# A change to a kernel

A Trainium2 kernel in raw Bass. Each change is traced through the code before it is run; then its result is given, and at the end why.

## The inputs

From the reference program:

~~~python
kernel_name = 'mk_adaln_d1_jaxref_r8_784c1a'
~~~

The reference program's inputs, by name, type and shape:

~~~text
L0_attn_x: float32 [4, 512, 128]
L0_attn_Wq: float32 [128, 128]
L0_attn_Wk: float32 [128, 128]
L0_attn_Wv: float32 [128, 128]
L0_attn_Wg: float32 [128, 128]
L0_attn_Wo: float32 [128, 128]
L0_attn_gn_w: float32 [128]
L0_attn_gn_b: float32 [128]
L0_ffn_W1: float32 [8, 128, 256]
L0_ffn_b1: float32 [8, 256]
L0_ffn_W3: float32 [8, 128, 256]
L0_ffn_b3: float32 [8, 256]
L0_ffn_W2: float32 [8, 256, 128]
L0_ffn_b2: float32 [8, 128]
L0_ffn_Wg: float32 [128, 8]
L0_ffn_bg: float32 [8]
L0_ffn_Wf: float32 [128, 128]
L0_ffn_bf: float32 [128]
L0_c: float32 [4, 128]
L0_wmod: float32 [128, 768]
~~~

## The kernel

This version passes the check below. Parts that the changes do not touch are left out, as marked.

~~~python
from contextlib import ExitStack
import numpy as np
import concourse.bass as bass
from concourse import mybir
F32 = mybir.dt.float32
F32R = mybir.dt.float32r
ALU = mybir.AluOpType
ACT = mybir.ActivationFunctionType
AX = mybir.AxisListType
P = 128
NB = 4
S = 512
C = S // P
D = 128
H = 16
DH = D // H
NE = 8
HID = 256
KB = HID // P
EPS = 1e-5
TOPK = 2
U = NE * KB
WK, WKR, WQ, WQR, WG, WV = range(6)
SA, CA, SB, CB = range(4)
GA, GB = range(2)
def shape_constants():
# ... lines 27 to 30 left out
    cos = np.tile(np.cos(emb).T, (H, 1)).astype(np.float32)
    sin = np.tile((np.sin(emb) * sign).T, (H, 1)).astype(np.float32)
# ... lines 33 to 37 left out
        same = row_head[:, None] == row_head[None, :]
        gather[:, dv, :] = same * ((row_dim[None, :] == dv) - 1.0 / DH) * scale
    mean = (row_head[:, None] == np.arange(H)[None, :]) / DH
    ident = np.eye(P)
    later = np.tile((np.arange(NE)[None, :] > np.arange(NE)[:, None]).reshape(1, -1), (P, 1))
    parts = [ident, cos, sin, mean, gamma, later, gather.reshape(D, -1)]
    return np.ascontiguousarray(np.concatenate(parts, axis=1), dtype=np.float32)
CONST_WIDTHS = [P, S, S, H, 1, NE * NE, DH * D]
CONST_AT = [sum(CONST_WIDTHS[:i]) for i in range(len(CONST_WIDTHS) + 1)]
def build(nc, x, w_att, wo_t, gn, w1, b1_t, w3, b3_t, w2, b2, wg, bg, wf, bf, c_t, wmod, consts, out):
    with ExitStack() as ctx:
        def sb(name, *shape, dt=F32):
            return ctx.enter_context(nc.sbuf_tensor(name, [P, *shape], dt))
        def sem(name):
            return ctx.enter_context(nc.semaphore(name))
        cst = sb("cst", CONST_AT[-1])
        ident, cos, sin, mean16, gamma, later, gather = [cst[:, a:b] for a, b in zip(CONST_AT, CONST_AT[1:])]
        gather = gather.rearrange("p (v d) -> p v d", v=DH)
        later = later.rearrange("p (i j) -> p i j", i=NE)
        wat = sb("wat", 6, D)
        wat_hi = sb("wat_hi", 6, D, dt=F32R)
        wat_lo = sb("wat_lo", 6, D, dt=F32R)
        wv_hi = sb("wv_hi", DH, H, DH, dt=F32R)
        wv_lo = sb("wv_lo", DH, H, DH, dt=F32R)
        wo_sb = sb("wo_sb", D)
        gn_sb = sb("gn_sb", 2)
        w13 = sb("w13", 2, NE, HID)
        w13_hi = sb("w13_hi", 2, NE, HID, dt=F32R)
        w13_lo = sb("w13_lo", 2, NE, HID, dt=F32R)
        b13 = sb("b13", 2, U)
        w2_sb = sb("w2_sb", U, D)
        b2_sb = sb("b2_sb", D)
        wg_sb = sb("wg_sb", NE)
        bg_bc = sb("bg_bc", NE)
        wf_sb = sb("wf_sb", D)
        bf_bc = sb("bf_bc", D)
        ct_sb = sb("ct_sb", NB)
        wmod_sb = sb("wmod_sb", 6, D)
        sct = sb("sct", NB)
        mod = sb("mod", 4, NB)
        gcol = sb("gcol", 5, 2, NB)
        gmod = sb("gmod", 2, NB, D)
# ... lines 80 to 105 left out
        x2 = sb("x2", 2, C, D)
        x2f = sb("x2f", 2, C, D)
# ... lines 108 to 114 left out
        prob = sb("prob", 2, C, NE)
        cmp = sb("cmp", 5, C, NE, NE)
        rank = sb("rank", C, NE)
        gw = sb("gw", 2, C, NE)
        gw_t = sb("gw_t", S)
        stage = w13[:].rearrange("p w e h -> p (w e h)").rearrange("p (n s) -> p n s", s=S)
        h1b, hu, hs = stage[:, 0:2], stage[:, 2:4], stage[:, 4:8]
        yg = sb("yg", 2, C, D)
        acc = sb("acc", 2, C, D)
        mix_t = sb("mix_t", S)
        ffg = sb("ffg", C, D)
        g_rep = acc
        ps = ctx.enter_context(nc.psum_tensor("ps", [P, 8, S], F32))
        H1, H3, Y, O, V, M = [ps[:, 0, :], ps[:, 1, :]], [ps[:, 2, :], ps[:, 3, :]], ps[:, 4, :], ps[:, 5, :], ps[:, 6, :], ps[:, 7, :]
        def tiled(ap):
            return ap.rearrange("p (c d) -> p c d", c=C)
        def tile(ap, c):
            return ap[:, c * P:(c + 1) * P]
        def by_head(w):
            return w[:, WV].bitcast(F32).rearrange("p (h v) -> p h v", h=H).unsqueeze(3).to_broadcast([P, H, DH, DH])
        x_in = [sem(f"x_in{b}") for b in range(NB)]
        wat_in, cst_in, gather_in, ct_in, mod_in, w13_in, w2_in, small_in = map(sem, ["wat_in", "cst_in", "gather_in", "ct_in", "mod_in", "w13_in", "w2_in", "small_in"])
# ... lines 137 to 140 left out
        wat_hi_ready, wat_lo_ready, w13_hi_ready, w13_lo_ready = map(sem, ["wat_hi_ready", "wat_lo_ready", "w13_hi_ready", "w13_lo_ready"])
# ... lines 142 to 149 left out
        osb_ready, osq_ready, var_ps, gsd_ready, grs_ready, grsbc_ready, grst_ps = map(sem, [
            "osb_ready", "osq_ready", "var_ps", "gsd_ready", "grs_ready", "grsbc_ready", "grst_ps"])
        z1_ready, z3_ready, wo_ps, att_ready, x2_ready, x2f_ready = map(sem, [
            "z1_ready", "z3_ready", "wo_ps", "att_ready", "x2_ready", "x2f_ready"])
        x2t_ps, h2_ready, h2_hi_ready, h2_lo_ready = map(sem, ["x2t_ps", "h2_ready", "h2_hi_ready", "h2_lo_ready"])
        lg_ps, lg_steps, exp_ready, ahead_ready, gw_ready, gwt_ps, gwt_ready, b2_ps, acc_set = map(sem, [
            "lg_ps", "lg_steps", "exp_ready", "ahead_ready", "gw_ready", "gwt_ps", "gwt_ready", "b2_ps", "acc_set"])
        h1_ps, h3_ps, h1b_ready, hu_ready, hs_ready, y_ps, yg_ready, acc_step = map(sem, [
            "h1_ps", "h3_ps", "h1b_ready", "hu_ready", "hs_ready", "y_ps", "yg_ready", "acc_step"])
        mixt_ps, mixt_ready, ff_ps, ffg_ready, res_ready, stored = map(sem, [
            "mixt_ps", "mixt_ready", "ff_ps", "ffg_ready", "res_ready", "stored"])
        LN1, NRM1, HT, PK, PQ, PG, DV0 = -2, -1, 0, 1, 2, 3, 4
        SQ = DV0 + DH + 1
        VAR, RSD, RST, WO, NRM2, LN2, LOG, TOP, RANK, GWT, B2 = [SQ + i for i in (1, 2, 6, 7, 8, 9, 10, 11, 12, 13, 14)]
        BACK = [U * b - LOG for b in range(NB)]
        FRONT = [BACK[0] + RST - RSD - 1, -12, BACK[2], BACK[3]]
        MIXT, FF = U + 5, U + 6
        DOWN = 3
        SLOTS = range(FRONT[0] + LN1, NB * U + FF - U + 1)
        ON_VECTOR = 3
        SPLIT_HI = FRONT[0] + PG
        SPLIT_LO = [FRONT[0] + PG] * ON_VECTOR + [FRONT[0] + DV0+8 + 1 * i for i in range(NE - ON_VECTOR)]
        def at(g, s):
            base = FRONT if s < RST else BACK
            return base.index(g - s) if g - s in base else None
        def closing(g, s):
            b, r = divmod(g - s, U)
            return b if r == 0 and 0 <= b < NB else None
        BANK = {"H10": H1[0], "H11": H1[1], "H30": H3[0], "H31": H3[1], "Y": Y, "O": O, "V": V, "M": M}
        K_BANKS, Q_BANKS = (("H10", "H11"), ("M", "V")), (("H30", "H31"), ("M", "V"))
        AHEAD = 2
        def v_bank(b, v):
            return "Y" if b < AHEAD and v % 2 else "V"
        def each_pair(b):
            pr = prob[:, b % 2]
            return pr.unsqueeze(2).to_broadcast([P, C, NE, NE]), pr.unsqueeze(3).to_broadcast([P, C, NE, NE])
        block = ctx.enter_context(nc.Block())
        @block.sync
        def _(sp):
            sp.dma_start(xs[:, 0], x[0].rearrange("(c p) d -> p c d", p=P)).then_inc(x_in[0], 16)
            sp.dma_start(wat[:], w_att).then_inc(wat_in, 16)
            sp.dma_start(cst[:, :CONST_AT[-2]], consts[:, :CONST_AT[-2]]).then_inc(cst_in, 16)
            sp.dma_start(gather, consts[:, CONST_AT[-2]:].rearrange("p (v d) -> p v d", v=DH)).then_inc(gather_in, 16)
            for dst, src in enumerate((w1, w3)):
                sp.dma_start(w13[:, dst], src.rearrange("e d h -> d e h")).then_inc(w13_in, 16)
            for b in range(1, NB):
                sp.dma_start(xs[:, b], x[b].rearrange("(c p) d -> p c d", p=P)).then_inc(x_in[b], 16)
            sp.dma_start(wo_sb[:], wo_t).then_inc(small_in, 16)
            sp.dma_start(gn_sb[:], gn).then_inc(small_in, 16)
            sp.dma_start(wg_sb[:], wg).then_inc(small_in, 16)
            sp.dma_start(bg_bc[:], bg.to_broadcast([P, NE])).then_inc(small_in, 16)
            sp.dma_start(b2_sb[0:NE, :], b2).then_inc(small_in, 16)
            sp.dma_start(wf_sb[:], wf).then_inc(small_in, 16)
            sp.dma_start(bf_bc[:], bf.to_broadcast([P, D])).then_inc(small_in, 16)
            sp.dma_start(b13[:, 0], b1_t).then_inc(small_in, 16)
            sp.dma_start(b13[:, 1], b3_t).then_inc(small_in, 16)
            sp.dma_start(w2_sb[:], w2.rearrange("e (k p) d -> p (e k) d", p=P)).then_inc(w2_in, 16)
            for b in range(NB):
                sp.wait_ge(res_ready, b + 1)
                sp.dma_start(out[b].rearrange("(c p) d -> p c d", p=P), x2f[:, b % 2]).then_inc(stored, 16)
            sp.wait_ge(stored, 16 * NB)
        SMALL = 9 * 16
        LG = 9
        LNC = 2 * C + 1
        @block.tensor
        def _(pe):
            reader = {}
            def take(bank):
                if bank in reader:
                    pe.wait_ge(*reader.pop(bank))
            def split3(dst, w_hi, w_lo, m_hi, m_lo):
                nc.tensor.matmul(dst, w_hi, m_hi, start=True, stop=False)
                nc.tensor.matmul(dst, w_hi, m_lo, start=False, stop=False)
                return nc.tensor.matmul(dst, w_lo, m_hi, start=False, stop=True)
            pe.wait_ge(mod_in, 16)
            pe.wait_ge(sct_ready, 1)
            for i, j in ((SA, 0), (CA, 1), (SB, 3), (CB, 4), (4 + GA, 2), (4 + GB, 5)):
                mm = nc.tensor.matmul(M[:, i * NB:(i + 1) * NB], wmod_sb[:, j, :], sct[:], start=True, stop=True)
            mm.then_inc(mod_ps, 1)
            reader["M"] = (mod_ready, 3)
            def project(bank, w, b):
                return split3(bank, wat_hi[:, w], wat_lo[:, w], h_hi[:, b % 2], h_lo[:, b % 2])
            def gate_rows(name, j):
                take(name)
                for row in range(NB):
                    mm = nc.tensor.matmul(tile(BANK[name], row), g_rep[:, j, row, :], ident, start=True, stop=True)
                mm.then_inc(gmod_ps, 1)
                reader[name] = (gmod_ready, j + 1)
            for g in SLOTS:
# ... lines 239 to 276 left out
                if (b := at(g, WO)) is not None:
# ... lines 278 to 281 left out
                    for c in range(C):
                        mm = nc.tensor.matmul(tile(M, c), tile(z3, c), wo_sb[:], start=True, stop=True)
                    mm.then_inc(wo_ps, 1)
                    reader["M"] = (att_ready, b + 1)
                if (b := at(g, LN2)) is not None:
                    pe.wait_ge(xn_ready[1], C * (b + 1))
                    take("M")
                    for c in range(C):
                        mm = nc.tensor.transpose(tile(M, c), xn[:, 1, c, :], ident)
                    mm.then_inc(x2t_ps, 1)
                    reader["M"] = (h2_ready, b + 1)
                if (b := at(g, LOG)) is not None:
                    pe.wait_ge(h2_ready, b + 1)
                    take("M")
                    for c in range(C):
                        mm = nc.tensor.matmul(M[:, c * NE:(c + 1) * NE], tile(h2_t, c), wg_sb[:], start=True, stop=True)
                    mm.then_inc(lg_ps, 1)
                    reader["M"] = (lg_steps, LG * b + 1)
                if (b := at(g, GWT)) is not None:
                    pe.wait_ge(gw_ready, b + 1)
                    take("M")
                    for c in range(C):
                        mm = nc.tensor.transpose(tile(M[0:NE], c), gw[:, b % 2, c, :], ident)
                    mm.then_inc(gwt_ps, 1)
                    reader["M"] = (gwt_ready, b + 1)
                if (b := at(g, B2)) is not None:
                    pe.wait_ge(gwt_ready, b + 1)
                    take("M")
                    for c in range(C):
                        mm = nc.tensor.matmul(tile(M, c), tile(gw_t[0:NE], c), b2_sb[0:NE, :], start=True, stop=True)
                    mm.then_inc(b2_ps, 1)
                    reader["M"] = (acc_set, b + 1)
                if (b := closing(g, MIXT)) is not None:
                    pe.wait_ge(acc_step, NE * (b + 1))
                    take("M")
                    for c in range(C):
                        mm = nc.tensor.transpose(tile(M, c), acc[:, b % 2, c, :], ident)
                    mm.then_inc(mixt_ps, 1)
                    reader["M"] = (mixt_ready, b + 1)
                if (b := closing(g, FF)) is not None:
                    pe.wait_ge(mixt_ready, b + 1)
                    take("M")
                    for c in range(C):
                        mm = nc.tensor.matmul(tile(M, c), tile(mix_t, c), wf_sb[:], start=True, stop=True)
                    mm.then_inc(ff_ps, 1)
                    reader["M"] = (ffg_ready, b + 1)
                if (b := at(g, PG)) is not None:
                    take("V")
                    project(V, WG, b).then_inc(g_ps, 1)
                    reader["V"] = (gate_ready, b + 1)
                for v in range(DH + 2):
                    if (b := at(g, DV0 + v)) is not None:
                        if v < DH:
                            name = v_bank(b, v)
                            take(name)
                            rep = [w[:, v].rearrange("p h d -> p (h d)") for w in (wv_hi, wv_lo)]
                            if b == 0 and v == 0:
                                pe.wait_ge(wv_ready, 2)
                            split3(BANK[name], rep[0], rep[1], h_hi[:, b % 2], h_lo[:, b % 2]).then_inc(v_ps, 1)
                            reader[name] = (kv_ready, DH * b + v + 1)
                        if b == 0 and v == 1:
                            gate_rows("M", GB)
                        if v >= 2:
# ... lines 345 to 349 left out
                            pe.wait_ge(qs_ready, n + 1)
                            nc.tensor.matmul(O, gather[:, v - 2, :], qs[:, n % 3], start=(v == 2), stop=(v == DH + 1)).then_inc(o_step, 1)
                            if v == DH + 1:
                                reader["O"] = (osb_ready, b + 1)
                if 0 <= g < NB * U:
# ... lines 355 to 359 left out
                    if g == 0:
                        pe.wait_ge(w13_hi_ready, NE)
                        pe.wait_ge(w13_lo_ready, NE)
                    if g < 2:
# ... lines 364 to 366 left out
                    hid = slice(k * P, (k + 1) * P)
                    split3(H1[g % 2], w13_hi[:, 0, e, hid], w13_lo[:, 0, e, hid], h2_hi[:, b % 2], h2_lo[:, b % 2]).then_inc(h1_ps, 1)
                    if g < 2:
                        take(f"H3{g}")
                    else:
                        pe.wait_ge(hu_ready, g - 1)
                    split3(H3[g % 2], w13_hi[:, 1, e, hid], w13_lo[:, 1, e, hid], h2_hi[:, b % 2], h2_lo[:, b % 2]).then_inc(h3_ps, 1)
                if g >= DOWN and (g - DOWN) % KB == 0 and (ex := (g - DOWN) // KB) < NB * NE:
                    pe.wait_ge(hs_ready, KB * ex + KB)
                    if ex == 0:
                        pe.wait_ge(w2_in, 16)
                        take("Y")
                    else:
                        pe.wait_ge(yg_ready, ex)
                    for c in range(C):
                        for k in range(KB):
                            mm = nc.tensor.matmul(tile(Y, c), tile(hs[:, (KB * ex + k) % 4], c), w2_sb[:, (ex % NE) * KB + k, :],
                                                  start=(k == 0), stop=(k == KB - 1))
                    mm.then_inc(y_ps, 1)
        @block.vector
        def _(dve):
            def over(ap):
                return ap.unsqueeze(2).to_broadcast([P, C, NE])
            def token_stats(src, b, which):
                chain, st, mo = ln_chain[which], stats[:, b % 2, which], mv[:, b % 2, which]
                for c in range(C):
                    nc.vector.bn_stats(st[:, c, :], src[:, c, :]).then_inc(chain, 1)
                for c in range(C):
                    dve.wait_ge(chain, LNC * b + c + 1)
                    nc.vector.bn_aggr(mo[:, c, :], st[:, c, :]).then_inc(chain, 1)
            def normalise(src, b, which):
                chain, mo, r = ln_chain[which], mv[:, b % 2, which], rstd[:, b % 2, which]
                dve.wait_ge(sd_ready[which], b + 1)
                nc.vector.reciprocal(r, sd[:, b % 2, which]).then_inc(chain, 1)
                dve.wait_ge(chain, LNC * (b + 1))
                for c in range(C):
                    nc.vector.tensor_scalar(xn[:, which, c, :], src[:, c, :], mo[:, c, 0:1], r[:, c:c + 1],
                                            ALU.subtract, ALU.mult).then_inc(xn_ready[which], 1)
            nc.vector.memset(eps[:], EPS).then_inc(eps_set, 1)
            for g in SLOTS:
                if 1 <= g < NB * U + 1:
                    n = g - 1
                    if n == 0:
                        dve.wait_ge(small_in, SMALL)
                    dve.wait_ge(h3_ps, n + 1)
                    dve.wait_ge(h1b_ready, n + 1)
                    if n >= 2:
                        dve.wait_ge(hs_ready, n - 1)
                    nc.vector.scalar_tensor_tensor(hu[:, n % 2], H3[n % 2], b13[:, 1, n % U:n % U + 1], h1b[:, n % 2],
                                                   ALU.add, ALU.mult).then_inc(hu_ready, 1)
                if g > DOWN and (g - DOWN - 1) % KB == 0 and (ex := (g - DOWN - 1) // KB) < NB * NE:
                    b, e = divmod(ex, NE)
                    dve.wait_ge(y_ps, ex + 1)
                    if e == 0:
                        dve.wait_ge(gw_ready, b + 1)
                    if ex >= 2:
                        dve.wait_ge(acc_step, ex - 1)
                    nc.vector.tensor_tensor(yg[:, ex % 2], tiled(Y), gw[:, b % 2, :, e:e + 1].to_broadcast([P, C, D]), ALU.mult).then_inc(yg_ready, 1)
                if (b := at(g, HT)) is not None:
                    if b == 0:
                        dve.wait_ge(mod_ready, 2)
                    dve.wait_ge(xt_ps, b + 1)
                    nc.vector.tensor_scalar(h_t[:], M, mod[:, CA, b:b + 1], mod[:, SA, b:b + 1], ALU.mult, ALU.add).then_inc(h_ready, 1)
                    dve.wait_ge(h_ready, b + 1)
                    if b >= 2:
                        dve.wait_ge(v_ps, DH * (b - 1))
                    nc.vector.tensor_copy(h_hi[:, b % 2], h_t[:]).then_inc(h_hi_ready, 1)
                    dve.wait_ge(h_hi_ready, b + 1)
                    nc.vector.tensor_tensor(h_lo[:, b % 2], h_t[:], h_hi[:, b % 2].bitcast(F32), ALU.subtract).then_inc(h_lo_ready, 1)
                for step, names, done, read, used, part in ((PK, K_BANKS, k_ps, rope_k, khat_ready, 0), (PQ, Q_BANKS, q_ps, rope_q, qhat_ready, 2)):
                    if (b := at(g, step)) is not None:
# ... lines 438 to 441 left out
                        for i, tab in enumerate((cos, sin)):
                            dve.wait_ge(done, 2 * b + i + 1)
                            nc.vector.tensor_tensor(rope[:, part + i], BANK[names[b >= AHEAD][i]], tab, ALU.mult).then_inc(read, 1)
                if at(g, VAR) == 0:
                    dve.wait_ge(small_in, SMALL)
                for e in range(ON_VECTOR):
                    if g == SPLIT_LO[e]:
                        dve.wait_ge(w13_hi_ready, e + 1)
                        nc.vector.tensor_tensor(w13_lo[:, :, e], w13[:, :, e], w13_hi[:, :, e].bitcast(F32), ALU.subtract).then_inc(w13_lo_ready, 1)
                if (b := at(g, RST)) is not None:
                    dve.wait_ge(grst_ps, b + 1)
                    dve.wait_ge(osb_ready, b + 1)
                    nc.vector.tensor_tensor(z1[:], M, o_sb[:], ALU.mult).then_inc(z1_ready, 1)
                    dve.wait_ge(z1_ready, b + 1)
                    dve.wait_ge(gate_ready, b + 1)
# ... lines 457 to 459 left out
                if (b := at(g, WO)) is not None:
                    dve.wait_ge(wo_ps, b + 1)
                    dve.wait_ge(gmod_ready, 2)
                    nc.vector.tensor_tensor(att[:], tiled(M), gmod[:, GA, b:b + 1, :].to_broadcast([P, C, D]), ALU.mult).then_inc(att_ready, 1)
                    dve.wait_ge(att_ready, b + 1)
                    if b >= 2:
                        dve.wait_ge(x2f_ready, b - 1)
                    nc.vector.tensor_tensor(x2[:, b % 2], att[:], xs[:, b], ALU.add).then_inc(x2_ready, 1)
                    dve.wait_ge(x2_ready, b + 1)
                    token_stats(x2[:, b % 2], b, 1)
                if (b := at(g, LN2)) is not None:
                    dve.wait_ge(x2t_ps, b + 1)
                    if b >= 1:
                        dve.wait_ge(lg_ps, b)
                    nc.vector.tensor_scalar(h2_t[:], M, mod[:, CB, b:b + 1], mod[:, SB, b:b + 1], ALU.mult, ALU.add).then_inc(h2_ready, 1)
                    dve.wait_ge(h2_ready, b + 1)
                    if b >= 2:
# ... lines 477 to 480 left out
                if (b := at(g, LOG)) is not None:
                    k = LG * b
                    dve.wait_ge(lg_ps, b + 1)
                    nc.vector.tensor_tensor(lg[:, 0], M[:, 0:C * NE].rearrange("p (c e) -> p c e", c=C),
                                            bg_bc[:].unsqueeze(1).to_broadcast([P, C, NE]), ALU.add).then_inc(lg_steps, 1)
                    dve.wait_ge(lg_steps, k + 1)
                    nc.vector.tensor_reduce(lmax[:], lg[:, 0], AX.X, ALU.max).then_inc(lg_steps, 1)
                    dve.wait_ge(lg_steps, k + 2)
                    nc.vector.tensor_tensor(lg[:, 1], lg[:, 0], over(lmax[:]), ALU.subtract).then_inc(lg_steps, 1)
                if (b := at(g, B2)) is not None:
                    dve.wait_ge(b2_ps, b + 1)
                    if b >= 2:
                        dve.wait_ge(mixt_ps, b - 1)
                    nc.vector.tensor_copy(acc[:, b % 2], tiled(M)).then_inc(acc_set, 1)
                if (b := closing(g, FF)) is not None:
                    dve.wait_ge(ff_ps, b + 1)
                    nc.vector.tensor_tensor(ffg[:], tiled(M), gmod[:, GB, b:b + 1, :].to_broadcast([P, C, D]), ALU.mult).then_inc(ffg_ready, 1)
                    dve.wait_ge(ffg_ready, b + 1)
                    dve.wait_ge(x2f_ready, b + 1)
                    nc.vector.tensor_tensor(x2f[:, b % 2], ffg[:], x2f[:, b % 2], ALU.add).then_inc(res_ready, 1)
                if (b := at(g, NRM2)) is not None:
                    if b >= 1:
                        dve.wait_ge(x2t_ps, b)
                    normalise(x2[:, b % 2], b, 1)
                for v in range(DH):
                    if (b := at(g, DV0 + v)) is not None:
                        n = DH * b + v
                        dve.wait_ge(v_ps, n + 1)
                        if v == 0:
                            dve.wait_ge(khat_ready, b + 1)
                        if n >= 2:
                            dve.wait_ge(state_ready, n - 1)
                        nc.vector.tensor_tensor(kv[:, n % 2], BANK[v_bank(b, v)], khat[:, b % 2], ALU.mult).then_inc(kv_ready, 1)
                        dve.wait_ge(kv_ready, n + 1)
                        if n >= 3:
                            dve.wait_ge(qs_ready, n - 2)
                        nc.vector.tensor_tensor_scan(state[:, n % 3], gamma.to_broadcast([P, S]), kv[:, n % 2], 0.0,
                                                     ALU.mult, ALU.add).then_inc(state_ready, 1)
                if (b := at(g, LN1)) is not None:
                    dve.wait_ge(x_in[b], 16)
                    token_stats(xs[:, b], b, 0)
                if (b := at(g, NRM1)) is not None:
# ... lines 523 to 525 left out
                    if b == 0:
# ... lines 527 to 529 left out
                        m_ps = M[:, 0:6 * NB].rearrange("p (i b) -> p i b", i=6)
                        nc.vector.tensor_scalar(mod[:, 0::2], m_ps[:, 0:4:2], 0.0, None, ALU.add).then_inc(mod_ready, 1)
                        nc.vector.tensor_scalar(mod[:, 1::2], m_ps[:, 1:4:2], 1.0, None, ALU.add).then_inc(mod_ready, 1)
                        nc.vector.tensor_scalar(gcol[:, 0], m_ps[:, 4:6], 0.0, None, ALU.add).then_inc(mod_ready, 1)
                        dve.wait_ge(mod_ready, 3)
# ... lines 535 to 571 left out
        def _(act):
# ... lines 573 to 576 left out
            def deviation(b, which):
                act.wait_ge(ln_chain[which], LNC * b + 2 * C)
                nc.scalar.activation(sd[:, b % 2, which], mv[:, b % 2, which, :, 1], ACT.Sqrt, bias=eps[:]).then_inc(sd_ready[which], 1)
            for g in SLOTS:
# ... lines 581 to 586 left out
                if (b := at(g, TOP)) is not None:
                    act.wait_ge(lg_steps, LG * b + 3)
                    nc.scalar.activation(lg[:, 2], lg[:, 1], ACT.Exp).then_inc(exp_ready, 1)
                if 1 <= g < NB * U + 1:
                    n = g - 1
                    if n == 0:
                        act.wait_ge(small_in, SMALL)
                    act.wait_ge(h1_ps, n + 1)
                    if n >= 2:
                        act.wait_ge(hu_ready, n - 1)
                    nc.scalar.activation(h1b[:, n % 2], H1[n % 2], ACT.Identity, bias=b13[:, 0, n % U:n % U + 1]).then_inc(h1b_ready, 1)
                if 2 <= g < NB * U + 2:
                    n = g - 2
                    act.wait_ge(hu_ready, n + 1)
                    if n >= 4:
                        act.wait_ge(y_ps, (n - 4) // KB + 1)
                    nc.scalar.activation(hs[:, n % 4], hu[:, n % 2], ACT.Silu).then_inc(hs_ready, 1)
                if g == FRONT[0] + NRM1:
                    act.wait_ge(wat_in, 16)
                    nc.scalar.activation(wat_hi[:], wat[:], ACT.Copy).then_inc(wat_hi_ready, 1)
                    act.wait_ge(wat_hi_ready, 1)
                    nc.scalar.activation(wv_hi[:].rearrange("p v h k -> p h v k"), by_head(wat_hi), ACT.Copy).then_inc(wv_ready, 1)
                if g == FRONT[0] + HT:
                    act.wait_ge(gcol_steps, 4)
                    nc.scalar.activation(g_rep[:], gcol[:, 4].unsqueeze(3).to_broadcast([P, 2, NB, P]), ACT.Copy).then_inc(grep_ready, 1)
                for step, j, bank in ((PK, GA, O), (DV0 + 1, GB, M)):
                    if at(g, step) == 0:
                        act.wait_ge(gmod_ps, j + 1)
                        nc.scalar.activation(gmod[:, j], tiled(bank), ACT.Copy).then_inc(gmod_ready, 1)
                if g == SPLIT_HI:
                    act.wait_ge(w13_in, 32)
                    for e in range(NE):
                        nc.scalar.activation(w13_hi[:, :, e], w13[:, :, e], ACT.Copy).then_inc(w13_hi_ready, 1)
                if (b := at(g, PG)) is not None:
                    act.wait_ge(g_ps, b + 1)
                    if b >= 2:
                        act.wait_ge(z3_ready, b - 1)
                    nc.scalar.activation(gate[:, b % 2], V, ACT.Silu).then_inc(gate_ready, 1)
                if (b := at(g, SQ)) is not None:
                    if b == 0:
                        act.wait_ge(small_in, SMALL)
                    act.wait_ge(o_step, DH * (b + 1))
                    if b >= 1:
                        act.wait_ge(z1_ready, b)
                        act.wait_ge(var_ps, b)
                    nc.scalar.activation(o_sq[:], O, ACT.Square).then_inc(osq_ready, 1)
                    nc.scalar.activation(o_sb[:], O, ACT.Copy, scale=gn_sb[:, 0:1]).then_inc(osb_ready, 1)
                if (b := at(g, VAR)) is not None:
                    act.wait_ge(var_ps, b + 1)
                    if b >= 1:
                        act.wait_ge(grs_ready, b)
                    nc.scalar.activation(gsd[:], M[:, 0:C * H], ACT.Sqrt, bias=eps[:]).then_inc(gsd_ready, 1)
                if (b := at(g, GWT)) is not None:
                    act.wait_ge(gwt_ps, b + 1)
                    if b >= 1:
                        act.wait_ge(b2_ps, b)
                    nc.scalar.activation(gw_t[0:NE], M[0:NE], ACT.Copy).then_inc(gwt_ready, 1)
                if (b := closing(g, MIXT)) is not None:
                    act.wait_ge(mixt_ps, b + 1)
                    if b >= 1:
                        act.wait_ge(ff_ps, b)
                    nc.scalar.activation(mix_t[:], M, ACT.Copy).then_inc(mixt_ready, 1)
        @block.gpsimd
        def _(pool):
            for g in SLOTS:
                if (b := at(g, PK)) is not None:
                    pool.wait_ge(rope_k, 2 * b + 2)
                    if b >= 2:
                        pool.wait_ge(kv_ready, DH * (b - 1))
                    nc.gpsimd.tensor_tensor(khat[:, b % 2], rope[:, 0], rope[:, 1], ALU.add).then_inc(khat_ready, 1)
                if g == FRONT[0] + PK:
                    pool.wait_ge(wat_lo_ready, 1)
                    nc.gpsimd.tensor_scalar(wv_lo[:].rearrange("p v h k -> p h v k"), by_head(wat_lo), 1.0, 0.0, ALU.mult, ALU.add).then_inc(wv_ready, 1)
                if (b := at(g, PQ)) is not None:
                    pool.wait_ge(rope_q, 2 * b + 2)
                    nc.gpsimd.tensor_tensor(qhat[:, b % 2], rope[:, 2], rope[:, 3], ALU.add).then_inc(qhat_ready, 1)
                for v in range(1, DH + 1):
                    if (b := at(g, DV0 + v)) is not None:
                        n = DH * b + v - 1
                        pool.wait_ge(state_ready, n + 1)
                        if v == 1:
                            pool.wait_ge(qhat_ready, b + 1)
                        if n >= 3:
                            pool.wait_ge(o_step, n - 2)
                        nc.gpsimd.tensor_tensor(qs[:, n % 3], state[:, n % 3], qhat[:, b % 2], ALU.mult).then_inc(qs_ready, 1)
                for e in range(ON_VECTOR, NE):
                    if g == SPLIT_LO[e]:
                        pool.wait_ge(w13_hi_ready, e + 1)
                        nc.gpsimd.tensor_tensor(w13_lo[:, :, e], w13[:, :, e], w13_hi[:, :, e].bitcast(F32), ALU.subtract).then_inc(w13_lo_ready, 1)
                if (b := at(g, NRM2)) is not None:
                    if b == 0:
                        pool.wait_ge(small_in, SMALL)
                        pool.wait_ge(gmod_ready, 2)
                        nc.gpsimd.tensor_tensor(gb_bf[:], gmod[:, GB], bf_bc[:].unsqueeze(1).to_broadcast([P, NB, D]), ALU.mult).then_inc(gbbf_ready, 1)
                        pool.wait_ge(gbbf_ready, 1)
                    pool.wait_ge(x2_ready, b + 1)
                    if b >= 2:
                        pool.wait_ge(stored, 16 * (b - 1))
                    nc.gpsimd.tensor_tensor(x2f[:, b % 2], x2[:, b % 2], gb_bf[:, b:b + 1, :].to_broadcast([P, C, D]), ALU.add).then_inc(x2f_ready, 1)
                if (b := at(g, TOP)) is not None:
                    pool.wait_ge(lg_steps, LG * b + 7)
                    if b >= 1:
                        pool.wait_ge(lg_steps, LG * b)
                    nc.gpsimd.tensor_tensor(cmp[:, 2], cmp[:, 0], later.unsqueeze(1).to_broadcast([P, C, NE, NE]), ALU.mult).then_inc(ahead_ready, 1)
                    pool.wait_ge(ahead_ready, 2 * b + 1)
                    pool.wait_ge(lg_steps, LG * b + 8)
                    nc.gpsimd.tensor_tensor(cmp[:, 3], cmp[:, 2], cmp[:, 1], ALU.add).then_inc(ahead_ready, 1)
                if g > DOWN and (g - DOWN - 1) % KB == 0 and (ex := (g - DOWN - 1) // KB) < NB * NE:
                    b = ex // NE
                    pool.wait_ge(yg_ready, ex + 1)
                    if ex % NE == 0:
                        pool.wait_ge(acc_set, b + 1)
                    else:
                        pool.wait_ge(acc_step, ex)
                    nc.gpsimd.tensor_tensor(acc[:, b % 2], acc[:, b % 2], yg[:, ex % 2], ALU.add).then_inc(acc_step, 1)
def kernel(**inputs):
    import concourse.bacc as bacc
    from concourse.bass_utils import run_bass_kernel_spmd
    a = {k.replace("L0_", ""): np.asarray(v) for k, v in inputs.items()}
    def turned(w):
        return w.reshape(D, H, 2, DH // 2)[:, :, ::-1].reshape(D, D)
    wq, wk = a["attn_Wq"].T, a["attn_Wk"].T
    arrays = {
        "x": a["attn_x"],
        "w_att": np.stack([wk, turned(wk), wq, turned(wq), a["attn_Wg"].T, a["attn_Wv"].T], axis=1),
        "wo_t": a["attn_Wo"].T,
        "gn": np.stack([a["attn_gn_w"], a["attn_gn_b"]], axis=1),
        "w1": a["ffn_W1"], "b1_t": a["ffn_b1"].reshape(U, P).T,
        "w3": a["ffn_W3"], "b3_t": a["ffn_b3"].reshape(U, P).T,
        "w2": a["ffn_W2"], "b2": a["ffn_b2"],
        "wg": a["ffn_Wg"], "bg": a["ffn_bg"].reshape(1, NE),
        "wf": a["ffn_Wf"], "bf": a["ffn_bf"].reshape(1, D),
        "c_t": a["c"].T, "wmod": a["wmod"],
        "consts": shape_constants(),
    }
    arrays = {k: np.ascontiguousarray(v) for k, v in arrays.items()}
    nc = bacc.Bacc("TRN2", target_bir_lowering=False, num_devices=1)
    args = [nc.dram_tensor(k, v.shape, mybir.dt.from_np(v.dtype), kind="ExternalInput").ap() for k, v in arrays.items()]
    args.append(nc.dram_tensor("out", (NB, S, D), F32, kind="ExternalOutput").ap())
# ... lines 726 to 729 left out
~~~

## The check

Each version is built for the chip and then run in the instruction-level simulator with its race detector on. The run must end, and the outputs must be finite and agree with the reference within bounds. A version can fail by a data race, a semaphore race, a deadlock, NaN or inf, wrong values, a read of memory that it has not written, or a refusal by the build. The simulator fills memory that was never written with NaN and refuses most reads of bytes that still belong to an earlier tile.

## Change 1, to the kernel above

~~~diff
--- before.py
+++ after.py
@@ -44,7 +44,7 @@
     return np.ascontiguousarray(np.concatenate(parts, axis=1), dtype=np.float32)
 CONST_WIDTHS = [P, S, S, H, 1, NE * NE, DH * D]
 CONST_AT = [sum(CONST_WIDTHS[:i]) for i in range(len(CONST_WIDTHS) + 1)]
-def build(nc, x, w_att, wo_t, gn, w1, b1_t, w3, b3_t, w2, b2, wg, bg, wf, bf, c_t, wmod, consts, out):
+def build(nc, x, w_att, wo_t, gn, w1, b1_t, w3, b3_t, w2_t, b2_t, wg, bg, wf, bf, c_t, wmod, consts, out):
     with ExitStack() as ctx:
         def sb(name, *shape, dt=F32):
             return ctx.enter_context(nc.sbuf_tensor(name, [P, *shape], dt))
@@ -65,8 +65,9 @@
         w13_hi = sb("w13_hi", 2, NE, HID, dt=F32R)
         w13_lo = sb("w13_lo", 2, NE, HID, dt=F32R)
         b13 = sb("b13", 2, U)
-        w2_sb = sb("w2_sb", U, D)
-        b2_sb = sb("b2_sb", D)
+        w2f = sb("w2f", U, D)
+        b2f = sb("b2f", D)
+        b2_sb = sb("b2_sb", NE)
         wg_sb = sb("wg_sb", NE)
         bg_bc = sb("bg_bc", NE)
         wf_sb = sb("wf_sb", D)
@@ -121,9 +122,9 @@
         h1b, hu, hs = stage[:, 0:2], stage[:, 2:4], stage[:, 4:8]
         yg = sb("yg", 2, C, D)
         acc = sb("acc", 2, C, D)
-        mix_t = sb("mix_t", S)
         ffg = sb("ffg", C, D)
-        g_rep = acc
+        g_rep = x2f
+        w2_half = [buf[:].rearrange("p n c d -> p (n c) d") for buf in (acc, yg)]
         ps = ctx.enter_context(nc.psum_tensor("ps", [P, 8, S], F32))
         H1, H3, Y, O, V, M = [ps[:, 0, :], ps[:, 1, :]], [ps[:, 2, :], ps[:, 3, :]], ps[:, 4, :], ps[:, 5, :], ps[:, 6, :], ps[:, 7, :]
         def tiled(ap):
@@ -156,19 +157,21 @@
             "lg_ps", "lg_steps", "exp_ready", "ahead_ready", "gw_ready", "gwt_ps", "gwt_ready", "b2_ps", "acc_set"])
         h1_ps, h3_ps, h1b_ready, hu_ready, hs_ready, y_ps, yg_ready, acc_step = map(sem, [
             "h1_ps", "h3_ps", "h1b_ready", "hu_ready", "hs_ready", "y_ps", "yg_ready", "acc_step"])
-        mixt_ps, mixt_ready, ff_ps, ffg_ready, res_ready, stored = map(sem, [
-            "mixt_ps", "mixt_ready", "ff_ps", "ffg_ready", "res_ready", "stored"])
+        w2f_ps, w2f_ready, b2f_ps, b2f_ready, ffg_ready, res_ready, stored = map(sem, [
+            "w2f_ps", "w2f_ready", "b2f_ps", "b2f_ready", "ffg_ready", "res_ready", "stored"])
         LN1, NRM1, HT, PK, PQ, PG, DV0 = -2, -1, 0, 1, 2, 3, 4
         SQ = DV0 + DH + 1
         VAR, RSD, RST, WO, NRM2, LN2, LOG, TOP, RANK, GWT, B2 = [SQ + i for i in (1, 2, 6, 7, 8, 9, 10, 11, 12, 13, 14)]
         BACK = [U * b - LOG for b in range(NB)]
         FRONT = [BACK[0] + RST - RSD - 1, -12, BACK[2], BACK[3]]
-        MIXT, FF = U + 5, U + 6
+        SUM = U + 4
         DOWN = 3
-        SLOTS = range(FRONT[0] + LN1, NB * U + FF - U + 1)
+        SLOTS = range(FRONT[0] + LN1, NB * U + SUM - U + 1)
+        FUSE = -5
+        FUSED = S // D
         ON_VECTOR = 3
         SPLIT_HI = FRONT[0] + PG
-        SPLIT_LO = [FRONT[0] + PG] * ON_VECTOR + [FRONT[0] + DV0+8 + 1 * i for i in range(NE - ON_VECTOR)]
+        SPLIT_LO = [FRONT[0] + DV0+8] * ON_VECTOR + [FRONT[0] + DV0+1 + 2 * i for i in range(NE - ON_VECTOR)]
         def at(g, s):
             base = FRONT if s < RST else BACK
             return base.index(g - s) if g - s in base else None
@@ -198,12 +201,13 @@
             sp.dma_start(gn_sb[:], gn).then_inc(small_in, 16)
             sp.dma_start(wg_sb[:], wg).then_inc(small_in, 16)
             sp.dma_start(bg_bc[:], bg.to_broadcast([P, NE])).then_inc(small_in, 16)
-            sp.dma_start(b2_sb[0:NE, :], b2).then_inc(small_in, 16)
+            sp.dma_start(b2_sb[:], b2_t).then_inc(small_in, 16)
             sp.dma_start(wf_sb[:], wf).then_inc(small_in, 16)
             sp.dma_start(bf_bc[:], bf.to_broadcast([P, D])).then_inc(small_in, 16)
             sp.dma_start(b13[:, 0], b1_t).then_inc(small_in, 16)
             sp.dma_start(b13[:, 1], b3_t).then_inc(small_in, 16)
-            sp.dma_start(w2_sb[:], w2.rearrange("e (k p) d -> p (e k) d", p=P)).then_inc(w2_in, 16)
+            for n, half in enumerate(w2_half):
+                sp.dma_start(half, w2_t[:, n * U // 2:(n + 1) * U // 2, :]).then_inc(w2_in, 16)
             for b in range(NB):
                 sp.wait_ge(res_ready, b + 1)
                 sp.dma_start(out[b].rearrange("(c p) d -> p c d", p=P), x2f[:, b % 2]).then_inc(stored, 16)
@@ -306,25 +310,28 @@
                     reader["M"] = (gwt_ready, b + 1)
                 if (b := at(g, B2)) is not None:
                     pe.wait_ge(gwt_ready, b + 1)
+                    if b == 0:
+                        pe.wait_ge(b2f_ready, 1)
                     take("M")
                     for c in range(C):
-                        mm = nc.tensor.matmul(tile(M, c), tile(gw_t[0:NE], c), b2_sb[0:NE, :], start=True, stop=True)
+                        mm = nc.tensor.matmul(tile(M, c), tile(gw_t[0:NE], c), b2f[0:NE, :], start=True, stop=True)
                     mm.then_inc(b2_ps, 1)
                     reader["M"] = (acc_set, b + 1)
-                if (b := closing(g, MIXT)) is not None:
-                    pe.wait_ge(acc_step, NE * (b + 1))
-                    take("M")
-                    for c in range(C):
-                        mm = nc.tensor.transpose(tile(M, c), acc[:, b % 2, c, :], ident)
-                    mm.then_inc(mixt_ps, 1)
-                    reader["M"] = (mixt_ready, b + 1)
-                if (b := closing(g, FF)) is not None:
-                    pe.wait_ge(mixt_ready, b + 1)
-                    take("M")
-                    for c in range(C):
-                        mm = nc.tensor.matmul(tile(M, c), tile(mix_t, c), wf_sb[:], start=True, stop=True)
-                    mm.then_inc(ff_ps, 1)
-                    reader["M"] = (ffg_ready, b + 1)
+                if (n := g - FUSE) in range(U // FUSED):
+                    if n == 0:
+                        pe.wait_ge(w2_in, 32)
+                        pe.wait_ge(small_in, SMALL)
+                    name = ("H10", "H30", "H11", "H31")[n]
+                    take(name)
+                    for i in range(FUSED):
+                        unit = n * FUSED + i
+                        mm = nc.tensor.matmul(tile(BANK[name], i), w2_half[unit // (U // 2)][:, unit % (U // 2), :], wf_sb[:], start=True, stop=True)
+                    mm.then_inc(w2f_ps, 1)
+                    reader[name] = (w2f_ready, n + 1)
+                    if n == 0:
+                        take("M")
+                        nc.tensor.matmul(M[0:NE, 0:D], b2_sb[:], wf_sb[:], start=True, stop=True).then_inc(b2f_ps, 1)
+                        reader["M"] = (b2f_ready, 1)
                 if (b := at(g, PG)) is not None:
                     take("V")
                     project(V, WG, b).then_inc(g_ps, 1)
@@ -374,13 +381,13 @@
                 if g >= DOWN and (g - DOWN) % KB == 0 and (ex := (g - DOWN) // KB) < NB * NE:
                     pe.wait_ge(hs_ready, KB * ex + KB)
                     if ex == 0:
-                        pe.wait_ge(w2_in, 16)
+                        pe.wait_ge(w2f_ready, U // FUSED)
                         take("Y")
                     else:
                         pe.wait_ge(yg_ready, ex)
                     for c in range(C):
                         for k in range(KB):
-                            mm = nc.tensor.matmul(tile(Y, c), tile(hs[:, (KB * ex + k) % 4], c), w2_sb[:, (ex % NE) * KB + k, :],
+                            mm = nc.tensor.matmul(tile(Y, c), tile(hs[:, (KB * ex + k) % 4], c), w2f[:, (ex % NE) * KB + k, :],
                                                   start=(k == 0), stop=(k == KB - 1))
                     mm.then_inc(y_ps, 1)
         @block.vector
@@ -422,6 +429,12 @@
                     if ex >= 2:
                         dve.wait_ge(acc_step, ex - 1)
                     nc.vector.tensor_tensor(yg[:, ex % 2], tiled(Y), gw[:, b % 2, :, e:e + 1].to_broadcast([P, C, D]), ALU.mult).then_inc(yg_ready, 1)
+                if (b := closing(g, SUM)) is not None:
+                    dve.wait_ge(acc_step, NE * (b + 1))
+                    nc.vector.tensor_tensor(ffg[:], acc[:, b % 2], gmod[:, GB, b:b + 1, :].to_broadcast([P, C, D]), ALU.mult).then_inc(ffg_ready, 1)
+                    dve.wait_ge(ffg_ready, b + 1)
+                    dve.wait_ge(x2f_ready, b + 1)
+                    nc.vector.tensor_tensor(x2f[:, b % 2], ffg[:], x2f[:, b % 2], ALU.add).then_inc(res_ready, 1)
                 if (b := at(g, HT)) is not None:
                     if b == 0:
                         dve.wait_ge(mod_ready, 2)
@@ -489,19 +502,11 @@
                     nc.vector.tensor_tensor(lg[:, 1], lg[:, 0], over(lmax[:]), ALU.subtract).then_inc(lg_steps, 1)
                 if (b := at(g, B2)) is not None:
                     dve.wait_ge(b2_ps, b + 1)
+                    if b == 0:
+                        dve.wait_ge(w2f_ps, U // FUSED)
                     if b >= 2:
-                        dve.wait_ge(mixt_ps, b - 1)
+                        dve.wait_ge(ffg_ready, b - 1)
                     nc.vector.tensor_copy(acc[:, b % 2], tiled(M)).then_inc(acc_set, 1)
-                if (b := closing(g, FF)) is not None:
-                    dve.wait_ge(ff_ps, b + 1)
-                    nc.vector.tensor_tensor(ffg[:], tiled(M), gmod[:, GB, b:b + 1, :].to_broadcast([P, C, D]), ALU.mult).then_inc(ffg_ready, 1)
-                    dve.wait_ge(ffg_ready, b + 1)
-                    dve.wait_ge(x2f_ready, b + 1)
-                    nc.vector.tensor_tensor(x2f[:, b % 2], ffg[:], x2f[:, b % 2], ALU.add).then_inc(res_ready, 1)
-                if (b := at(g, NRM2)) is not None:
-                    if b >= 1:
-                        dve.wait_ge(x2t_ps, b)
-                    normalise(x2[:, b % 2], b, 1)
                 for v in range(DH):
                     if (b := at(g, DV0 + v)) is not None:
                         n = DH * b + v
@@ -613,15 +618,15 @@
                     if at(g, step) == 0:
                         act.wait_ge(gmod_ps, j + 1)
                         nc.scalar.activation(gmod[:, j], tiled(bank), ACT.Copy).then_inc(gmod_ready, 1)
-                if g == SPLIT_HI:
-                    act.wait_ge(w13_in, 32)
-                    for e in range(NE):
-                        nc.scalar.activation(w13_hi[:, :, e], w13[:, :, e], ACT.Copy).then_inc(w13_hi_ready, 1)
                 if (b := at(g, PG)) is not None:
                     act.wait_ge(g_ps, b + 1)
                     if b >= 2:
                         act.wait_ge(z3_ready, b - 1)
                     nc.scalar.activation(gate[:, b % 2], V, ACT.Silu).then_inc(gate_ready, 1)
+                if g == SPLIT_HI:
+                    act.wait_ge(w13_in, 32)
+                    for e in range(NE):
+                        nc.scalar.activation(w13_hi[:, :, e], w13[:, :, e], ACT.Copy).then_inc(w13_hi_ready, 1)
                 if (b := at(g, SQ)) is not None:
                     if b == 0:
                         act.wait_ge(small_in, SMALL)
@@ -641,11 +646,13 @@
                     if b >= 1:
                         act.wait_ge(b2_ps, b)
                     nc.scalar.activation(gw_t[0:NE], M[0:NE], ACT.Copy).then_inc(gwt_ready, 1)
-                if (b := closing(g, MIXT)) is not None:
-                    act.wait_ge(mixt_ps, b + 1)
-                    if b >= 1:
-                        act.wait_ge(ff_ps, b)
-                    nc.scalar.activation(mix_t[:], M, ACT.Copy).then_inc(mixt_ready, 1)
+                if (n := g - FUSE) in range(U // FUSED):
+                    act.wait_ge(w2f_ps, n + 1)
+                    bank = (H1[0], H3[0], H1[1], H3[1])[n]
+                    nc.scalar.activation(w2f[:, n * FUSED:(n + 1) * FUSED], tiled(bank), ACT.Copy).then_inc(w2f_ready, 1)
+                    if n == 0:
+                        act.wait_ge(b2f_ps, 1)
+                        nc.scalar.activation(b2f[0:NE], M[0:NE, 0:D], ACT.Copy).then_inc(b2f_ready, 1)
         @block.gpsimd
         def _(pool):
             for g in SLOTS:
@@ -713,7 +720,7 @@
         "gn": np.stack([a["attn_gn_w"], a["attn_gn_b"]], axis=1),
         "w1": a["ffn_W1"], "b1_t": a["ffn_b1"].reshape(U, P).T,
         "w3": a["ffn_W3"], "b3_t": a["ffn_b3"].reshape(U, P).T,
-        "w2": a["ffn_W2"], "b2": a["ffn_b2"],
+        "w2_t": a["ffn_W2"].transpose(2, 0, 1).reshape(D, U, P), "b2_t": a["ffn_b2"].T,
         "wg": a["ffn_Wg"], "bg": a["ffn_bg"].reshape(1, NE),
         "wf": a["ffn_Wf"], "bf": a["ffn_bf"].reshape(1, D),
         "c_t": a["c"].T, "wmod": a["wmod"],
~~~

### Trace

1. The hunks in order.
- `build` takes `w2_t`, `b2_t`; the host arrays follow in the same positions.
- `w2_sb` becomes `w2f`; new `b2f` [P, D]; `b2_sb` is now [P, NE].
- `mix_t` removed; `g_rep` moves from `acc` to `x2f`; `w2_half` views `acc` and `yg`.
- Semaphores `mixt_*`, `ff_ps` replaced by `w2f_*`, `b2f_*`.
- `MIXT`, `FF` replaced by `SUM = U + 4`; `FUSE = -5`, `FUSED = 4`; `SPLIT_LO` moved.
- sync: two `w2_t` loads on `w2_in`; `b2_sb` load changed.
- tensor: `B2` reads `b2f`; MIXT and FF removed; fusing matmuls into H10, H30, H11, H31 and M added; DOWN waits `w2f_ready`.
- vector: a SUM block is added; B2 waits change; the FF block and the block `if (b := at(g, NRM2))` are removed.
- scalar: SPLIT_HI moved below PG; MIXT copy removed; fuse copies added.

2. Slot numbers. DH = 8, so SQ = 13, VAR = 14, RSD = 15, RST = 19, WO = 20, NRM2 = 21, LN2 = 22, LOG = 23, TOP = 24, GWT = 26, B2 = 27. U = 16, so BACK = [-23, -7, 9, 25]. FRONT[0] = -23 + 19 - 15 - 1 = -20, and FRONT = [-20, -12, 9, 25]. Fusing covers g = -5..-2. For b = 0, WO is at -3, NRM2 at -2, LN2 at -1, LOG at 0, B2 at 4.

3. Loads. `half` is [128, 8, 128] and each source slice `w2_t[:, 0:8, :]`, `w2_t[:, 8:16, :]` is [128, 8, 128]. Could the shared semaphore admit a half-landed load? The only wait is `pe.wait_ge(w2_in, 32)`, the full sum of both DMAs, so neither can be partial. `b2_t` is [128, 8] into `b2_sb` [128, 8]; the nine small loads still total SMALL = 144.

4. Who overwrites `acc` and `yg` while they hold W2? `acc` is first written by the vector copy at B2, b = 0, after `dve.wait_ge(w2f_ps, U // FUSED)`, which is 4. That matmul count is attached to the last matmul of each group, and matmuls complete in program order per the Trainium skill's TensorE page. `yg` is first written after `y_ps` 1, whose matmuls follow the fusing ones on the same engine. The old writer of `acc`, the `g_rep` copy, now writes `x2f`. Closed.

5. `g_rep` in `x2f`: ACT writes it at g = -20, and PE reads it for `gate_rows` (GB at g = -15). Pool's first `x2f` write at NRM2, b = 0 follows `pool.wait_ge(gmod_ready, 2)`, which follows both `gmod_ps` increments. The b = 1 write comes later on Pool after that wait. Both halves are released in time.

6. Fusing values. `lhsT = w2_half[...][:, unit, :]` is W2 transposed [D, 128 hidden], `rhs = wf_sb`, so the output is W2·Wf, 128 columns. Four units fill 512 fp32, one bank. ACT copies `tiled(bank)` [P, 4, 128] to `w2f[:, 4n:4n+4]`; trip n = 3 covers units 12..15. `b2f` is [8, 128] from `M[0:NE, 0:D]`. PE waits `w2f_ready` 4 before reading `w2f`, and `b2f_ready` 1 before reading `b2f`. ACT reading PSUM and writing fp32 SBUF is legal.

7. Bank release. At g = -5 PE calls `take("H10")`, then `take("M")`. b = 1 rope steps are at -11 and -10, b = 0 at -19 and -18, so those banks' users precede. The lines that record their readers are left out; no guess is made. The added `reader[name] = (w2f_ready, n + 1)` matches ACT's order n = 0..3. M's new reader `(b2f_ready, 1)` is incremented once. Does ACT at -5 wait on something PE issues later? It waits `w2f_ps` 1 and `b2f_ps` 1, both issued in PE's slot -5. No cycle from the printed lines.

8. SPLIT_LO: vector at -20 + 12 = -8; Pool at -15, -13, -11, -9, -7 for e = 3..7. All need `w13_hi_ready` up to 8, issued by ACT at g = -17 after PG. `w13_lo_ready` still reaches 3 + 5 = 8 before g = 0's wait. Closed.

9. SUM: `closing(g, 20)` gives g = 20, 36, 52, 68; SLOTS ends at 64 + 20 - 16 + 1 = 69 exclusive, so 68 is included. Expert 7 of b = 0 has ex = 7, with yg and acc at g = 3 + 1 + 14 = 18, so `acc_step` 8 is issued before it. `acc` reuse at b = 2 waits `ffg_ready` 1, the read of `acc[:, 0]`. The bias `bf` and the gate stay folded through `gb_bf`, so the algebra holds.

10. Removed blocks and their increments. FF's work reappears as SUM. Where does the NRM2 block reappear? It held `normalise(x2[:, b % 2], b, 1)`. No added line in the vector section calls `normalise`; the only vector addition of a block is SUM. That call produced three things: the reciprocal's increment of `ln_chain[1]`, the write of `xn[:, 1]`, and C = 4 increments of `xn_ready[1]` per batch.

11. Could a second call sit in the left-out lines? Those lines are unchanged from the passing version. `LNC = 2 * C + 1` = 9 counts per batch: 4 bn_stats, 4 bn_aggr, 1 reciprocal. `normalise` waits `LNC * (b + 1)`. A second call with which = 1 per batch would make 10 increments, disagreeing with LNC, so the removed call was the one. Pool's printed NRM2 block only writes `x2f`, and it increments `gbbf_ready` and `x2f_ready`, not `xn_ready[1]`.

12. Follow the missing increments at g = -1, b = 0. PE: `pe.wait_ge(xn_ready[1], C * (b + 1))` needs 4, and the value is 0. PE never issues the x2 transpose nor `x2t_ps`. Vector at LN2: `dve.wait_ge(x2t_ps, b + 1)` needs 1 and stops. PE also never reaches `lg_ps` or `h1_ps`; ACT then stops at `lg_steps` or `h1_ps`; Pool stops at TOP on `lg_steps`. `res_ready` stays 0, so sync never passes `sp.wait_ge(res_ready, b + 1)`.

13. Does anything fail before slot -1? The stale `xn[:, 1]` is never read, because the transpose is behind the stuck wait. Steps 3 to 8 show the new accesses up to that point ordered, apart from reader records in left-out lines. The space total shrinks: `mix_t` goes (2048 bytes per partition), while `b2f` and the smaller `b2_sb` together add only 32 bytes. Operand shapes and memories in the new instructions are legal.

14. Weighing. The missing `normalise` is certain on every schedule and blocks PE at the first LN2. The fusing rearrangement itself closes. A wrong value could only come from a run that ends, and this one cannot end. The forecast is a hang with PE on `xn_ready[1]` and the vector engine on `x2t_ps`.

Verdict before the run: it deadlocks (chance of passing: 2 in 100).

### Result

The version deadlocked.

~~~text
DeadlockException: Deadlock detected!
simulate(): machine quiescent with 9 timeline(s) still parked — deadlock:
  Core 0: PE is stuck at I-292 (EventSemaphore, just before kernel.py:294): xn2_ready (Sem131) is 0 and must be >= 4. Nothing found on this core adds to it.
  Core 0: ACT is stuck at I-2485 (Activation, kernel.py:594): lg_steps (Sem167) is 0 and must be >= 3. DVE I-1679 (TensorTensor, kernel.py:497) would add 1, but comes 7 instructions after I-1667, where DVE is stuck; 35 more instructions would add to it.
  Core 0: DVE is stuck at I-1667 (TensorScalarPtr, kernel.py:487): x2t_ps (Sem162) is 0 and must be >= 1. PE I-296 (Matmult, kernel.py:294) would add 1, but comes 4 instructions after I-292, where PE is stuck; 3 more instructions would add to it.
  Core 0: SP is stuck at I-73 (DMACopy, kernel.py:213): res_ready (Sem188) is 0 and must be >= 1. DVE I-1948 (TensorTensor, kernel.py:437) would add 1, but comes 163 instructions after I-1667, where DVE is stuck; 3 more instructions would add to it.
  Core 0: PL is stuck at I-2995 (EventSemaphore, just before kernel.py:678): state_ready (Sem146) is 15 and must be >= 16. DVE I-1677 (TensorScalarPtr, kernel.py:522) would add 1, but comes 6 instructions after I-1667, where DVE is stuck; 16 more instructions would add to it.
~~~

## Trying a fix

Steps 10 to 12 found it: removing the vector NRM2 block deleted `normalise(x2[:, b % 2], b, 1)`. PE's `xn2_ready` is therefore 0 against 4 at line 294, leaving DVE waiting for `x2t_ps` 1; ACT, SP and Pool stop behind DVE.

~~~diff
--- before.py
+++ after.py
@@ -508,4 +508,8 @@
                         dve.wait_ge(ffg_ready, b - 1)
                     nc.vector.tensor_copy(acc[:, b % 2], tiled(M)).then_inc(acc_set, 1)
+                if (b := at(g, NRM2)) is not None:
+                    if b >= 1:
+                        dve.wait_ge(x2t_ps, b)
+                    normalise(x2[:, b % 2], b, 1)
                 for v in range(DH):
                     if (b := at(g, DV0 + v)) is not None:
~~~

The restored call supplies four `xn_ready[1]` increments per batch and the ninth `ln_chain[1]` count. Its `x2t_ps` wait again protects `xn[:, 1]`. PE already passed the fusing slots -5 to -2, so their bank waits do not deadlock. The remaining risk lies in what the hang hid: the reuse of `acc`, `yg` and `x2f`, SUM's order, and the fused values. The printed waits and algebra support all of these. Chance of passing: 91 in 100.

The patched version passed the check.

The run confirms that the restored block ends the hang and that nothing hidden behind it fails the check; the patched version was not run on a chip. The patch cures the fault and keeps the fused weights, SUM and the freed `mix_t`. It adds no order beyond the kernel's before the change. The other printed blocks show no second place to mend. No run tested the other hunks one by one.

## Why change 1 failed

The rule comes from the code: a wait for at least a count is met only if the program still issues that many increments, on a path that does not itself depend on the wait. Before the change, the vector engine's NRM2 block supplied them ahead of LN2. A chip would be harmed too, since the Trainium skill's page on debugging hangs names unsatisfiable semaphore waits as a cause of a hang; this was not run.

The trace in hindsight. Steps 10 to 12 decided it: the removed call, the LNC = 9 count that speaks against a hidden second call, and the unmet wait at g = -1.

Step 12 is false in "Pool stops at TOP on `lg_steps`". For b = 0, TOP is at g = 1. Pool stops one slot earlier, at g = 0, where b = 1 and v = 8 give n = 15 and `pool.wait_ge(state_ready, n + 1)` needs 16. The vector engine's code has that increment at g = -1 after the LN2 block, so the value stays 15.

Step 11 is false in "only writes `x2f`": for b = 0 Pool's NRM2 block also writes `gb_bf`. It still adds nothing to `xn_ready[1]`, so the forecast is unaffected.

Step 10 is incomplete in "three things": the removed call also wrote `rstd[:, b % 2, 1]`, which does not change the forecast.

Step 7 left the reader records in left-out lines open. The patched version keeps the fusing lines unchanged and passes, which settles that doubt for the simulator.

To carry over. When a change removes or moves code, list every semaphore increment in that code. For each remaining wait that needs one of them, find where the new code still issues it, on a path that does not itself depend on that wait.
